# A change to a kernel

A Trainium2 kernel in raw Bass. Each change is traced through the code before it is run; then its result is given, and at the end why.

## The inputs

From the reference program:

~~~python
kernel_name = 'mk_adaln_ffn_d1_seqx_r4_560e10'
~~~

The reference program's inputs, by name, type and shape:

~~~text
x: float32 [16, 256, 256]
condB_zX: float32 [16]
condB_zY: float32 [16]
condB_zR: float32 [16]
L0_ffn_ln1_w: float32 [256]
L0_ffn_ln1_b: float32 [256]
L0_ffn_in_proj_w: float32 [768, 256]
L0_ffn_in_proj_b: float32 [768]
L0_ffn_out_proj_w: float32 [256, 256]
L0_ffn_out_proj_b: float32 [256]
L0_ffn_ln2_w: float32 [256]
L0_ffn_ln2_b: float32 [256]
L0_ffn_router_w: float32 [8, 256]
L0_ffn_w1: float32 [8, 256, 512]
L0_ffn_w2: float32 [8, 512, 256]
~~~

## The kernel

This version passes the check below. Parts that the changes do not touch are left out, as marked.

~~~python
from contextlib import ExitStack
import concourse.bass as bass
from concourse import mybir
P = 128
F32 = mybir.dt.float32
F32R = mybir.dt.float32r
BF16 = mybir.dt.bfloat16
I32 = mybir.dt.int32
U32 = mybir.dt.uint32
ALU = mybir.AluOpType
ACT = mybir.ActivationFunctionType
AX = mybir.AxisListType.X
EPS = 1e-5
def adaln_moe_block(nc, x, zX, zY, zR, ln1_w, ln1_b, in_w, in_b, out_w, out_b, ln2_w, ln2_b,
                    router_w, w1, w2, out):
    S, B, H = x.shape
    NH, D = 16, H // 16
    E, _, F = w1.shape
    HC, FC = H // P, F // P
    G = B // P * S
    ENDS = (5, 9, 13, 18, 23, 28, G)
    GROUPS = [range(a, b) for a, b in zip((0,) + ENDS, ENDS)]
    NG = len(GROUPS)
    GMAX = max(len(r) for r in GROUPS)
    FIRST = [0] + [2 * e - (E - 1) for e in ENDS[:-1]] + [2 * G + E - 1]
    ALL = FIRST[NG]
    TMAX = max(b - a for a, b in zip(FIRST, FIRST[1:]))
    CAP = G * P + P
    ROW = H + 1 + E
    RING = 16
    NX = 6
    NY = 4
    SCALE = float(D) ** -0.5
    DU = 6
    TP = 4
    NPV = 3
    ctx = ExitStack()
    with ctx:
        def sb(name, shape, dt=F32):
            return ctx.enter_context(nc.sbuf_tensor(name, shape, dt))
        def psum(name):
            return ctx.enter_context(nc.psum_tensor(name, [P, 512], F32))
        def sem(name):
            return ctx.enter_context(nc.semaphore(name))
        def pair(name):
            return [sem(f"{name}{i}") for i in range(2)]
        xs_d = nc.dram_tensor("xs_d", [E * (CAP + P), ROW], F32).ap()
# ... lines 48 to 71 left out
        du = sb("du", [P, DU, H])
# ... lines 73 to 76 left out
        h2T = sb("h2T", [P, HC, P])
        q = sb("q", [P, 2, H])
        qk_prod = sb("qk_prod", [P, 2, TP * H])
        pv_prod = sb("pv_prod", [P, NPV, TP * H])
        sc = sb("sc", [P, 2, NH * S])
        pr = sb("pr", [P, 2, NH * S])
        x1 = sb("x1", [P, 2, H])
        small = sb("small", [P, 64])
        rs = sb("rs", [P, 128])
        tt = sb("tt", [P, 2, TMAX, E])
        tf = sb("tf", [P, 3, TMAX])
        junk = sb("junk", [P, 2])
        mv = sb("mv", [P, 2, 2])
        rstd = sb("rstd", [P, 3])
        logits = sb("logits", [P, G, E])
        top8 = sb("top8", [P, G, 8])
        idx8 = sb("idx8", [P, G, 8], U32)
        idxf = sb("idxf", [P, 2, GMAX])
        smalli = sb("smalli", [P, 8], I32)
        chosen = sb("chosen", [P, GMAX * E], BF16)
# ... lines 97 to 109 left out
        b_tr, b_qk, b_v, b_at, b_x, b_h, b_t, b_y = [psum(n) for n in
            ("b_tr", "b_qk", "b_v", "b_at", "b_x", "b_h", "b_t", "b_y")]
        names = """const_ready params_in z_in win_in bias_in wT_ready wT_sb wr_sb bias_split bias_lo_in alpha_ready
            w1_in w2_in
            sums_ready scaled du_ready stats1 stats2 rstd1 rstd2 xhat1 xhat2 hT_ready hT_sb h2T_ready h2T_sb
            qkv_ready qk_sb v_sb sc_ready exp_ready pv_piece pv_used aT_sb o_ready x1_ready lg_ready lg_sb
            rt_sub rt_exp rt_m rt_cum rt_cum_sb slots_ready tab_ready pre_ready
            x_tr xT_sb h_ready gelu_done hT2_ready hmT_sb y_ready y_sb y_added pre_done
            dve_chain pool_chain""".split()
        s = {n: sem(n) for n in names}
        x_in, x1_added = [pair(n) for n in ("x_in", "x1_added")]
        xin_in = [sem(f"xin_in{i}") for i in range(NX)]
        scattered = [sem(f"scattered{i}") for i in range(NG)]
        NCOPY = 4
        copied = [sem(f"copied{i}") for i in range(NCOPY)]
        wraw = kv[:, 0:8, :]
        wrraw = kv[0:E, 16, :]
        braw = kv[0:1, 17:21, :]
        blo = pv_prod[0:1, 0, :].bitcast(F32R)
        NPIECE = [(g % S) // TP + 1 for g in range(G)]
        PIECES = [sum(NPIECE[:g]) for g in range(G + 1)]
        NPLACES = 2 + S // TP
        ROUTE = {GROUPS[r][-1] + 3: r for r in range(NG - 1)}
        PER = 3
        SCATTER = {}
        for g, r in ROUTE.items():
            for i, step in enumerate(GROUPS[r]):
                SCATTER[g + 2 + i // PER, i % PER] = step
        PLACES = {0: (), 1: (0,), 2: (0, 1), 3: (0, 1, 2), 4: (0, 0, 1, 2)}
        LATER = {1: (2,), 2: (3, 4), 3: (2, 3, 4)}
        WANT = [0] * 10 + [1, 1, 1, 2, 2, 2, 2] + [2, 1, 1, 1, 1, 1, 2, 2] + [2, 2, 2, 2, 2, 2, 2, 2, 2, 2]
        def group_of(j):
            return [r for r in range(NG) if j >= FIRST[r]][-1]
        def scattered_by(r):
            return max([g for (g, n), step in SCATTER.items() if step == GROUPS[r][-1]] + [G + 3 if r == NG - 1 else 0])
        SLOTS = {(g, n): [] for g in range(-3, G + 3) for n in range(NPLACES)}
        at = -1
        for g in range(G + 3):
            for n in (PLACES if g != S else LATER)[WANT[g]]:
                if scattered_by(group_of(max(at + 3, 0))) < g:
                    SLOTS[g, n].append(at)
                    at += 1
        LEFT = range(at, ALL)
        TAIL = FIRST[NG - 1]
        def projected_late(g):
            return g > S
        def diffused_late(g):
            return g >= S
        W1_FROM = 1
        W2_FROM = 3
        def runs(g0, n):
            out, g = [], g0
            while g < g0 + n:
                k = min(g0 + n - g, RING - g % RING)
                out.append((g, g % RING, k))
                g += k
            return out
        def done_in(g):
            return [j for n in range(NPLACES) for j in SLOTS.get((g, n), ()) if j >= 1]
        def half_of(g):
            return g // S, g % S
        block = ctx.enter_context(nc.Block())
        @block.sync
        def _(sp):
            def col(a):
                return a.rearrange("(k p) -> p k", p=P)
            for i, a in enumerate((zX, zY, zR)):
                sp.dma_start(z[:, i, :], a.rearrange("(o n) -> o n", o=1).to_broadcast([P, S])).then_inc(s["z_in"], 16)
            def load(g):
                c, p = half_of(g)
                i = g % 2
                if g >= 2:
                    sp.wait_ge(s["du_ready"], g - 1)
                sp.dma_start(xp[:, i, 1:H + 1], x[p, c * P:(c + 1) * P, :]).then_inc(x_in[i], 16)
                up, dn = xud[:, i, 0, :], xud[:, i, 1, :]
                if c == 0:
                    sp.dma_start(up[0:1, :], x[p, 1:2, :]).then_inc(x_in[i], 16)
                    sp.dma_start(up[1:P, :], x[p, 0:P - 1, :]).then_inc(x_in[i], 16)
                    sp.dma_start(dn, x[p, 1:P + 1, :]).then_inc(x_in[i], 16)
                else:
                    sp.dma_start(up, x[p, c * P - 1:(c + 1) * P - 1, :]).then_inc(x_in[i], 16)
                    sp.dma_start(dn[0:P - 1, :], x[p, c * P + 1:(c + 1) * P, :]).then_inc(x_in[i], 16)
                    sp.dma_start(dn[P - 1:P, :], x[p, B - 2:B - 1, :]).then_inc(x_in[i], 16)
            load(0)
            sp.dma_start(braw[:, 0:3, :], in_b.rearrange("(o t h) -> o t h", o=1, h=H)).then_inc(s["bias_in"], 16)
            sp.dma_start(braw[:, 3:4, :], out_b.rearrange("(o t h) -> o t h", o=1, h=H)).then_inc(s["bias_in"], 16)
            sp.dma_start(wraw[:, 0:6, :], in_w.rearrange("(t p) h -> p t h", p=P)).then_inc(s["win_in"], 16)
            sp.dma_start(wraw[:, 6:8, :], out_w.rearrange("(t p) h -> p t h", p=P)).then_inc(s["win_in"], 16)
            sp.dma_start(wrraw, router_w).then_inc(s["win_in"], 16)
            load(1)
            for i, a in enumerate((ln1_w, ln1_b, ln2_w, ln2_b)):
                sp.dma_start(ln[:, i, :], col(a), allow_slow_non_contiguous=True).then_inc(s["params_in"], 16)
            sp.wait_ge(s["bias_split"], 2)
            sp.dma_start(bias[1:2, :].bitcast(F32), blo.bitcast(F32)).then_inc(s["bias_lo_in"], 16)
            def copy_x(i):
                n = S * B // NCOPY
                sp.dma_start(out_rows[i * n:(i + 1) * n, :],
                             x.rearrange("s b h -> (s b) h")[i * n:(i + 1) * n, :]).then_inc(copied[i], 16)
            def tile_in(j):
                if j in FIRST:
                    r = group_of(j)
                    sp.wait_ge(s["tab_ready"], r + 1)
                    sp.wait_ge(scattered[r], 32 * len(GROUPS[r]))
                    if r == NG - 1:
                        sp.wait_ge(s["pre_done"], 16 * E)
                if j >= NX:
                    sp.wait_ge(s["y_added"], 16 * (j - NX + 1))
                row = sp.value_load(tabr[0:1, j:j + 1], min_val=0, max_val=E * CAP - P)
                sp.dma_start(xin[:, j % NX, :], xs_d[bass.ds(row, P), :]).then_inc(xin_in[j % NX], 16)
            def slot(j):
                if j == -1:
                    tile_in(0)
                    tile_in(1)
                if j + 3 < ALL:
                    tile_in(j + 3)
            def place(g, n):
                for j in SLOTS[g, n]:
                    slot(j)
            for g in range(-3, G + 3):
                if 2 <= g + 4 < G:
                    load(g + 4)
                if 0 <= g - W1_FROM < E:
                    e = g - W1_FROM
                    sp.dma_start(w1_s[:, e * HC * F:(e + 1) * HC * F].rearrange("p (k f) -> p k f", k=HC),
                                 w1[e].rearrange("(k p) f -> p k f", p=P)).then_inc(s["w1_in"], 16)
                if 0 <= g - W2_FROM < E:
                    e = g - W2_FROM
# ... lines 237 to 240 left out
                for n in range(NPLACES):
                    place(g, n)
            for j in LEFT:
                slot(j)
            for i in range(NCOPY):
                sp.wait_ge(copied[i], 16)
            for i in range(2):
                sp.wait_ge(x1_added[i], 16 * (G // 2))
            sp.wait_ge(s["y_added"], 16 * ALL)
        @block.gpsimd
        def _(pool):
            links = [0]
            def link(ins):
                links[0] += 1
                ins.then_inc(s["pool_chain"], 1)
                pool.wait_ge(s["pool_chain"], links[0])
            link(pool.memset(rstd[:, 2:3], -0.5))
            link(pool.memset(ident[:, :], 0.0))
            pool.affine_select(out=ident[:, :], in_=ident[:, :], compare_op=ALU.not_equal, fill=1.0, base=0,
                               pattern=[[-1, P]], channel_multiplier=1).then_inc(s["const_ready"], 1)
            pool.wait_ge(s["z_in"], 16 * 3)
            link(pool.tensor_tensor(alpha[:, 0, :], z[:, 0, :], z[:, 1, :], ALU.add))
            link(pool.tensor_scalar(alpha[:, 0, :], alpha[:, 0, :], -2.0, None, ALU.mult))
            link(pool.tensor_tensor(alpha[:, 0, :], alpha[:, 0, :], z[:, 2, :], ALU.add))
            pool.tensor_scalar(alpha[:, 1, :], z[:, 2, :], -1.0, None, ALU.mult).then_inc(s["alpha_ready"], 1)
            def later_constants():
                link(pool.memset(ones_b[:, :], 1.0))
                pool.affine_select(out=lower[:, :], in_=ones_b[:, :], compare_op=ALU.is_gt, fill=0.0, base=0,
                                   pattern=[[1, P]], channel_multiplier=-1).then_inc(s["const_ready"], 1)
                pool.memset(ones_r[:, :].bitcast(F32), 1.0).then_inc(s["const_ready"], 1)
                links_of = [pool.iota(iota_i[:, 0:TMAX], [[1, TMAX]], base=0, channel_multiplier=0),
                            pool.iota(iota_i[:, TMAX:TMAX + E], [[CAP, E]], base=P, channel_multiplier=0),
                            pool.iota(iota_i[:, TMAX + E:TMAX + 2 * E], [[CAP, E]], base=P - 1, channel_multiplier=-1),
                            pool.iota(iota_i[:, TMAX + 2 * E:TMAX + 3 * E], [[P, E]], base=E * CAP, channel_multiplier=1),
                            pool.iota(iota_i[:, TMAX + 3 * E:TMAX + 3 * E + 1], [[1, 1]], base=0, channel_multiplier=1),
                            pool.iota(idt[:, :].rearrange("p (c s) -> p c s", c=G // S), [[P, G // S], [B, S]], base=0,
                                      channel_multiplier=1)]
                link(links_of[-1])
                link(pool.memset(zrow[:, :], 0.0))
                pool.tensor_copy(iota_f[:, :], iota_i[:, :])
                pool.tensor_copy(zrow[:, H:H + 1].bitcast(I32), idt[:, 0:1]).then_inc(s["const_ready"], 1)
            def neighbours(g):
                i = g % 2
                pool.wait_ge(x_in[i], 64 * (g // 2 + 1))
                link(pool.tensor_copy(xp[:, i, 0:H + 2:H + 1], xp[:, i, 2:H:H - 3]))
                link(pool.tensor_tensor(xud[:, i, 0, :], xud[:, i, 0, :], xud[:, i, 1, :], ALU.add))
                pool.tensor_tensor(xud[:, i, 1, :], xp[:, i, 0:H], xp[:, i, 2:H + 2], ALU.add).then_inc(s["sums_ready"], 1)
            def diffuse(g):
                i = g % 2
                d = du[:, g % DU, :]
                pool.wait_ge(s["scaled"], 3 * (g + 1))
                link(pool.tensor_tensor(d, d, xp[:, i, 1:H + 1], ALU.mult))
                link(pool.tensor_tensor(d, d, xud[:, i, 0, :], ALU.add))
                pool.tensor_tensor(d, d, xud[:, i, 1, :], ALU.add).then_inc(s["du_ready"], 1)
            def deviation(g, k):
                pool.wait_ge(s[("stats1", "stats2")[k]], g + 1)
                link(pool.tensor_scalar(rstd[:, k:k + 1], mv[:, k, 1:2], EPS, None, ALU.add))
                pool.tensor_tensor(rstd[:, k:k + 1], rstd[:, k:k + 1], rstd[:, 2:3], ALU.pow).then_inc(s[("rstd1", "rstd2")[k]], 1)
            def scatter(g):
                r = [r for r in range(NG) if g in GROUPS[r]][0]
                if g == GROUPS[r][0]:
                    pool.wait_ge(s["slots_ready"], r + 1)
                for k in range(2):
                    pool.indirect_dma_start(xs_d, bass.IndirectOffsetOnAxis(ap=slot_row[:, k, g:g + 1], axis=0),
                                            ring[:, g % RING, :], None).then_inc(scattered[r], 16)
            def prefix():
                pool.wait_ge(s["pre_ready"], 1)
                for e in range(E):
                    pool.indirect_dma_start(xs_d, bass.IndirectOffsetOnAxis(ap=pre_row[:, e:e + 1], axis=0),
                                            zrow[:, :], None).then_inc(s["pre_done"], 16)
            def add_x1(g):
                c, p = half_of(g)
                pool.wait_ge(s["x1_ready"], g + 1)
                if c == 0 and p % (S // NCOPY) == 0:
                    pool.wait_ge(copied[p // (S // NCOPY)], 16)
                pool.dma_start(out[p, c * P:(c + 1) * P, :], x1[:, g % 2, :], accum_op=ALU.add).then_inc(x1_added[g % 2], 16)
            def add_y(j):
                pool.wait_ge(s["y_sb"], j + 1)
                if j in FIRST:
                    for i in range(2):
                        pool.wait_ge(x1_added[i], 16 * len([g for g in range(ENDS[group_of(j)]) if g % 2 == i]))
                if j >= 1:
                    pool.wait_ge(s["y_added"], 16 * j)
                pool.indirect_dma_start(out_rows, bass.IndirectOffsetOnAxis(ap=xin[:, j % NX, H:H + 1].bitcast(U32), axis=0),
                                        y[:, j % NY, :], None, compute_op=ALU.add).then_inc(s["y_added"], 16)
            def scatter_at(g, n):
                if (g, n) in SCATTER:
                    scatter(SCATTER[g, n])
            for g in range(-3, G + 3):
                if 0 <= g + 2 < G:
                    deviation(g + 2, 0)
                for j in done_in(g - 1):
                    add_y(j - 1)
                scatter_at(g, 0)
                if g + 3 < G:
                    neighbours(g + 3)
                scatter_at(g, 1)
                if 0 <= g - 2 < G:
                    deviation(g - 2, 1)
                    add_x1(g - 2)
                if g + 3 < G:
                    diffuse(g + 3)
                if g == -3:
                    later_constants()
                if g == list(ROUTE)[0] + 3:
                    prefix()
                scatter_at(g, 2)
            left = [j - 1 for j in done_in(G + 2)] + list(range(LEFT[0] - 1, ALL))
            while left[0] < LEFT[1]:
                add_y(left.pop(0))
            for g in GROUPS[NG - 1]:
                scatter(g)
            for j in left:
                add_y(j)
        @block.scalar
        def _(act):
            def flat(t):
                return t[:, :, :].rearrange("p k b -> p (k b)")
            def scale(g):
                i, p = g % 2, g % S
                if g == 0:
                    act.wait_ge(s["alpha_ready"], 1)
                if g >= DU:
                    act.wait_ge(s["x1_ready"], g - DU + 1)
                act.wait_ge(x_in[i], 64 * (g // 2 + 1))
                act.activation(du[:, g % DU, :], xp[:, i, 1:H + 1], ACT.Identity, bias=alpha[:, 0, p:p + 1],
                               scale=alpha[:, 1, p:p + 1]).then_inc(s["scaled"], 1)
                act.wait_ge(s["sums_ready"], g + 1)
                act.activation(xud[:, i, 0, :], xud[:, i, 0, :], ACT.Copy, scale=z[:, 1, p:p + 1]).then_inc(s["scaled"], 1)
                act.activation(xud[:, i, 1, :], xud[:, i, 1, :], ACT.Copy, scale=z[:, 0, p:p + 1]).then_inc(s["scaled"], 1)
            def affine(dst, bank, k):
                for c in range(HC):
                    ins = act.activation(dst[:, c * P:(c + 1) * P], bank[:, c * P:(c + 1) * P], ACT.Identity,
                                         scale=ln[:, 2 * k, c:c + 1], bias=ln[:, 2 * k + 1, c:c + 1])
                return ins
            def setup():
                act.wait_ge(s["bias_in"], 32)
                act.activation(bias[0:1, :], braw.rearrange("o a h -> o (a h)"), ACT.Copy).then_inc(s["bias_split"], 1)
                for k in range(HC):
                    qk_bank, vo_bank = ((b_x, b_h), (b_t, b_y))[k]
                    act.wait_ge(s["wT_ready"], 2 * k + 1)
                    act.activation(wqkv[:, k, 0:2 * H], qk_bank[:, :], ACT.Copy).then_inc(s["wT_sb"], 1)
                    act.wait_ge(s["wT_ready"], 2 * k + 2)
                    act.activation(wqkv[:, k, 2 * H:3 * H], vo_bank[:, 0:H], ACT.Copy).then_inc(s["wT_sb"], 1)
                    act.activation(wo[:, k, :], vo_bank[:, H:2 * H], ACT.Copy).then_inc(s["wT_sb"], 1)
                act.wait_ge(s["wT_ready"], 5)
                act.activation(wr[:, :], b_at[:, 0:HC * E], ACT.Copy).then_inc(s["wr_sb"], 1)
            def turned_in(j):
                act.wait_ge(s["x_tr"], j + 1)
                affine(xT, b_x, 1).then_inc(s["xT_sb"], 1)
            def gelu(j):
                act.wait_ge(s["h_ready"], j + 1)
                act.activation(hm[:, :], b_h[:, :], ACT.Gelu).then_inc(s["gelu_done"], 1)
            def turned_h(j):
                act.wait_ge(s["hT2_ready"], j + 1)
                act.activation(hmT[:, :], b_t[:, :], ACT.Copy).then_inc(s["hmT_sb"], 1)
            def result(j):
                if j in FIRST:
                    act.wait_ge(s["tab_ready"], group_of(j) + 1)
                e = act.value_load(tab[0:1, j:j + 1], min_val=0, max_val=E - 1)
                act.wait_ge(s["y_ready"], j + 1)
                if j >= NY:
                    act.wait_ge(s["y_added"], 16 * (j - NY + 1))
                act.activation(y[:, j % NY, :], b_y[:, 0:H], ACT.Copy,
                               scale=xin[:, j % NX, bass.ds(e + (H + 1), 1)]).then_inc(s["y_sb"], 1)
            def slot(j):
                if j == -1:
                    turned_in(0)
                else:
                    turned_h(j)
                if 0 <= j - 1 < TAIL:
                    result(j - 1)
                if j + 1 < ALL:
                    gelu(j + 1)
                if j + 2 < ALL:
                    turned_in(j + 2)
            def place(g, n):
                for j in SLOTS[g, n]:
                    slot(j)
            def exponentials(g):
                n = NH * (g % S + 1)
                act.wait_ge(s["sc_ready"], g + 1)
                act.activation(pr[:, g % 2, 0:n], sc[:, g % 2, 0:n], ACT.Exp, scale=SCALE).then_inc(s["exp_ready"], 1)
            def queries_keys(g):
                p = g % S
                act.wait_ge(s["qkv_ready"], g + 1)
                act.activation(q[:, g % 2, :], b_qk[:, 0:H], ACT.Copy).then_inc(s["qk_sb"], 1)
                if p == 0 and g > 0:
                    act.wait_ge(s["sc_ready"], g)
                act.activation(kv[:, p, :], b_qk[:, H:2 * H], ACT.Copy).then_inc(s["qk_sb"], 1)
            def values(g):
                if g == S:
                    act.wait_ge(s["pv_piece"], PIECES[S - 1] + 1)
                act.activation(kv[:, S + g % S, :], b_v[:, 0:H], ACT.Copy).then_inc(s["v_sb"], 1)
            def odds(r):
                n = len(GROUPS[r])
                act.wait_ge(s["rt_sub"], r + 1)
                act.activation(odd[:, 0:n * E], odd[:, 0:n * E], ACT.Exp).then_inc(s["rt_exp"], 1)
            act.wait_ge(s["alpha_ready"], 1)
            act.activation(junk[:, 1:2], alpha[:, 0, 0:1], ACT.Copy)
            for g in range(-3, G + 3):
                if 0 <= g - 2 < G:
                    act.wait_ge(s["pv_used"], PIECES[g - 1])
                    if g - 2 >= 1:
                        act.wait_ge(s["o_ready"], g - 2)
                    act.activation(flat(aT), b_at[:, 0:H], ACT.Copy).then_inc(s["aT_sb"], 1)
                if g - 3 >= 0:
                    act.wait_ge(s["h2T_ready"], g - 2)
                    if g - 3 >= 1:
                        act.wait_ge(s["lg_ready"], g - 3)
                    affine(flat(h2T), b_tr, 1).then_inc(s["h2T_sb"], 1)
                if g == -3:
                    scale(0)
                    setup()
                if 0 <= g - 1 < G:
                    exponentials(g - 1)
                if g - 1 in ROUTE:
                    odds(ROUTE[g - 1])
                if 0 < g + 3 < G and not diffused_late(g):
                    scale(g + 3)
                if g >= 0 and SLOTS[g, 0] and g < G:
                    act.activation(junk[:, 0:1], junk[:, 1:2], ACT.Gelu)
                if g == S:
                    values(S)
                if 0 <= g + 1 < G:
                    queries_keys(g + 1)
# ... lines 467 to 471 left out
                    if g == -2:
                        act.wait_ge(s["params_in"], 16 * 4)
                    if g + 2 >= 1:
                        act.wait_ge(s["qkv_ready"], g + 2)
                    affine(flat(hT), b_tr, 0).then_inc(s["hT_sb"], 1)
                place(g, 1)
                if 0 < g + 3 < G and diffused_late(g):
                    scale(g + 3)
                if g - 3 >= 0:
                    act.wait_ge(s["lg_ready"], g - 2)
                    act.activation(logits[:, g - 3, :], b_tr[:, H:H + E], ACT.Copy).then_inc(s["lg_sb"], 1)
                for n in range(2, NPLACES):
                    place(g, n)
            slot(LEFT[0])
# ... lines 486 to 489 left out
        def _(dve):
            count = [0]
            def tick(ins):
                count[0] += 1
                ins.then_inc(s["dve_chain"], 1)
                return count[0]
            def need(n):
                dve.wait_ge(s["dve_chain"], n)
            def link(ins):
                need(tick(ins))
            def spread(col, n, m):
                return col.rearrange("p (n o) -> p n o", o=1).to_broadcast([P, n, m])
            dve.wait_ge(s["bias_split"], 1)
            dve.tensor_tensor(blo, braw.rearrange("o a h -> o (a h)"), bias[0:1, :].bitcast(F32),
                              ALU.subtract).then_inc(s["bias_split"], 1)
            def unit(src, g, k):
                dve.wait_ge(s[("rstd1", "rstd2")[k]], g + 1)
                if k == 0 and g >= 2:
                    dve.wait_ge(s["hT_ready"], g - 1)
                if k == 1 and g >= RING:
                    r = [r for r in range(NG) if g - RING in GROUPS[r]][0]
                    dve.wait_ge(scattered[r], 32 * len(GROUPS[r]))
                dst = hn[:, g % 2, :] if k == 0 else ring[:, g % RING, 0:H]
                dve.tensor_scalar(dst, src, mv[:, k, 0:1], rstd[:, k:k + 1], ALU.subtract,
                                  ALU.mult).then_inc(s[("xhat1", "xhat2")[k]], 1)
            def result(j):
                if j in FIRST:
                    dve.wait_ge(s["tab_ready"], group_of(j) + 1)
                e = dve.value_load(tab[0:1, j:j + 1], min_val=0, max_val=E - 1)
                dve.wait_ge(s["y_ready"], j + 1)
                dve.wait_ge(s["y_added"], 16 * (j - NY + 1))
                dve.tensor_scalar(y[:, j % NY, :], b_y[:, 0:H], xin[:, j % NX, bass.ds(e + (H + 1), 1)],
                                  live[:, j - TAIL:j - TAIL + 1], ALU.mult, ALU.mult).then_inc(s["y_sb"], 1)
            def top(g):
                dve.wait_ge(s["lg_sb"], g + 1)
                n = tick(dve.max(top8[:, g, :], logits[:, g, :]))
                return n, g
            def top_index(n_g):
                n, g = n_g
                need(n)
                return tick(dve.max_index(idx8[:, g, :], top8[:, g, :], logits[:, g, :]))
            def route_a(r, last):
                g0, n = GROUPS[r][0], len(GROUPS[r])
                ohv = oh[:, :, 0:n * E].rearrange("p k (g e) -> p k g e", e=E)
# ... lines 534 to 539 left out
                link(last)
                dve.tensor_tensor(chosen[:, 0:n * E], oh[:, 0, 0:n * E], oh[:, 1, 0:n * E], ALU.add).then_inc(s["rt_m"], 1)
                dve.tensor_tensor(odd[:, 0:n * E].rearrange("p (g e) -> p g e", e=E), logits[:, g0:g0 + n, :],
                                  top8[:, g0:g0 + n, 0:1].to_broadcast([P, n, E]), ALU.subtract).then_inc(s["rt_sub"], 1)
            base, done, acc, top_of, s8, l8 = [rs[:, 16 * i:16 * i + E + 1] for i in range(6)]
            cnt, full, d8, col = [rs[:, 96 + 8 * i:104 + 8 * i] for i in range(4)]
            def counted(r):
                n = len(GROUPS[r])
                dve.wait_ge(s["rt_cum"], r + 1)
                dve.tensor_copy(sums[:, 0:(n + 1) * E], b_at[:, 0:(n + 1) * E]).then_inc(s["rt_cum_sb"], 1)
            def counts_from_zero():
                dve.memset(done[:, 0:E], 0.0)
                dve.memset(acc[:, :], 0.0)
                dve.memset(top_of[:, :], 1.0)
                link(dve.tensor_copy(base[:, 0:E], ebase))
            def weigh(r):
                g0, n = GROUPS[r][0], len(GROUPS[r])
                A = odd[:, 0:n * E].rearrange("p (g e) -> p g e", e=E)
# ... lines 558 to 622 left out
                    link(dve.tensor_tensor(tf[:, 2, 0:m], tf[:, 2, 0:m], tf[:, 1, 0:m], ALU.min))
                    dve.tensor_copy(row, tf[:, 2, 0:m])
                    link(dve.tensor_tensor(tf[:, 1, 0:m], tf[:, 1, 0:m], tf[:, 2, 0:m], ALU.subtract))
                    dve.tensor_scalar(live[:, 0:m], tf[:, 1, 0:m], iota_p, None, ALU.is_le)
                need(te)
                dve.tensor_copy(tab[:, FIRST[r]:FIRST[r + 1]], tf[:, 0, 0:m]).then_inc(s["tab_ready"], 1)
            for g in range(-3, G + 3):
                T = g % S + 1
                aggregated = False
                def stats():
                    dve.wait_ge(s["du_ready"], g + 3)
                    return tick(dve.bn_stats(small[:, 48:54], du[:, (g + 2) % DU, :]))
                def aggregate(st):
                    need(st)
                    if g + 2 >= 1:
                        dve.wait_ge(s["xhat1"], g + 2)
                    dve.bn_aggr(mv[:, 0, :], small[:, 48:54]).then_inc(s["stats1"], 1)
                if 0 <= g < G:
                    scv = sc[:, g % 2, 0:NH * T].rearrange("p (n t) -> p n t", t=T)
                    dve.wait_ge(s["qk_sb"], 2 * (g + 1))
                    if g >= 2:
                        dve.wait_ge(s["exp_ready"], g - 1)
                    made, summed = [], []
                    def multiply(m):
                        t0, t1 = m * TP, min(T, m * TP + TP)
                        if m >= 2:
                            need(summed[m - 2])
                        made.append(tick(dve.tensor_tensor(
                            qk_prod[:, m % 2, 0:(t1 - t0) * H].rearrange("p (t h) -> p t h", h=H),
                            q[:, g % 2, :].rearrange("p (o h) -> p o h", o=1).to_broadcast([P, t1 - t0, H]),
                            kv[:, t0:t1, :], ALU.mult)))
                    def add_up(m):
                        t0, t1 = m * TP, min(T, m * TP + TP)
                        need(made[m])
                        summed.append(tick(dve.tensor_reduce(
                            scv.rearrange("p n t -> p t n")[:, t0:t1, :],
                            qk_prod[:, m % 2, 0:(t1 - t0) * H].rearrange("p (t n d) -> p t n d", n=NH, d=D), AX, ALU.add)))
                    for m in range(NPIECE[g]):
                        multiply(m)
                        if m == 0 and g + 2 < G:
                            st = stats()
                        if m >= 1:
                            add_up(m - 1)
                        if m == 1 and g + 2 < G:
                            aggregate(st)
                            aggregated = True
                    add_up(NPIECE[g] - 1)
                if 0 <= g + 2 < G and not aggregated:
                    aggregate(st if g >= 0 else stats())
                if 0 <= g < G:
                    need(summed[-1])
                    link(dve.tensor_reduce(small[:, 0:NH], scv, AX, ALU.max))
                    dve.tensor_tensor(scv, scv, spread(small[:, 0:NH], NH, T), ALU.subtract).then_inc(s["sc_ready"], 1)
                if 0 <= g - 2 < G:
                    dve.wait_ge(s["o_ready"], g - 1)
                    if g - 2 >= 2:
                        dve.wait_ge(x1_added[g % 2], 16 * ((g - 2) // 2))
                    dve.tensor_tensor(x1[:, g % 2, :], du[:, (g - 2) % DU, :], b_at[:, H:2 * H], ALU.add).then_inc(s["x1_ready"], 1)
                if g - 1 in ROUTE:
                    counted(ROUTE[g - 1])
                if 0 <= g + 2 < G:
                    unit(du[:, (g + 2) % DU, :], g + 2, 0)
                st = None
                if 0 <= g - 2 < G:
                    dve.wait_ge(s["x1_ready"], g - 1)
                    st = tick(dve.bn_stats(small[:, 54:60], x1[:, g % 2, :]))
                v = g - 1
                T = v % S + 1
                if 0 <= v < G:
                    dve.wait_ge(s["exp_ready"], v + 1)
                    prv = pr[:, v % 2, 0:NH * T].rearrange("p (n t) -> p n t", t=T)
                    total = tick(dve.tensor_reduce(small[:, 16:16 + NH], prv, AX, ALU.add))
                    if st:
                        need(st)
                        if g - 2 >= 1:
                            dve.wait_ge(s["xhat2"], g - 2)
                        dve.bn_aggr(mv[:, 1, :], small[:, 54:60]).then_inc(s["stats2"], 1)
                        st = None
                    need(total)
                    total = tick(dve.reciprocal(small[:, 32:32 + NH], small[:, 16:16 + NH]))
                    ordered = top(g - 4) if 0 <= g - 4 and g - 1 not in ROUTE else None
                    need(total)
                    total = tick(dve.tensor_tensor(prv, prv, spread(small[:, 32:32 + NH], NH, T), ALU.mult))
                    if ordered:
                        top_index(ordered)
                    need(total)
                    dve.wait_ge(s["v_sb"], v + 1)
                    def value_products(m):
                        t0, t1 = m * TP, min(T, m * TP + TP)
                        at = PIECES[v] + m
                        if at >= NPV:
                            dve.wait_ge(s["pv_used"], at - NPV + 1)
                        dve.tensor_tensor(pv_prod[:, at % NPV, 0:(t1 - t0) * H].rearrange("p (t n d) -> p t n d", n=NH, d=D),
                                                kv[:, S + t0:S + t1, :].rearrange("p t (n d) -> p t n d", d=D),
                                                pr[:, v % 2, 0:NH * T].rearrange("p (n t o) -> p t n o", t=T, o=1)[:, t0:t1, :, :].to_broadcast([P, t1 - t0, NH, D]),
                                          ALU.mult).then_inc(s["pv_piece"], 1)
                    for m in range(NPIECE[v]):
                        value_products(m)
                if st:
                    need(st)
                    dve.wait_ge(s["xhat2"], g - 2)
                    dve.bn_aggr(mv[:, 1, :], small[:, 54:60]).then_inc(s["stats2"], 1)
                if 0 <= g - 2 < G:
                    unit(x1[:, g % 2, :], g - 2, 1)
                for step in ([g - 4, g - 3] if g == G + 1 else [g - 3] if g in ROUTE or g > G + 1 else []):
                    last = top_index(top(step))
                if g in ROUTE:
                    if ROUTE[g] == 0:
                        dve.wait_ge(s["const_ready"], 4)
                        counts_from_zero()
                    route_a(ROUTE[g], last)
# ... lines 734 to 741 left out
        def _(pe):
# ... lines 743 to 752 left out
            def turn_in(j, i, loads):
                pe.wait_ge(xin_in[i], loads * 16)
                if j >= 1:
                    pe.wait_ge(s["xT_sb"], j)
                for k in range(HC):
                    mm = pe.transpose(b_x[:, k * P:(k + 1) * P], xin[:, i, k * P:(k + 1) * P], ident[:, :])
                mm.then_inc(s["x_tr"], 1)
            def expert(j):
                return pe.value_load(tab[0:1, j:j + 1], min_val=0, max_val=E - 1)
            def up(j, e):
                pe.wait_ge(s["xT_sb"], j + 1)
                for k in range(HC):
                    mm = pe.matmul(b_h[:, :], xT[:, k * P:(k + 1) * P], w1_s[:, bass.ds(e * (HC * F) + k * F, F)],
                                   start=(k == 0), stop=(k == HC - 1))
                mm.then_inc(s["h_ready"], 1)
            def turn_h(j):
                pe.wait_ge(s["gelu_done"], j + 1)
                for k in range(FC):
                    mm = pe.transpose(b_t[:, k * P:(k + 1) * P], hm[:, k * P:(k + 1) * P], ident[:, :])
                mm.then_inc(s["hT2_ready"], 1)
# ... lines 773 to 780 left out
            def next_expert(j):
                if j in FIRST:
                    pe.wait_ge(s["tab_ready"], group_of(j) + 1)
                return expert(j)
            loaded = {}
            def slot(j):
                if j == -1:
                    pe.wait_ge(s["w1_in"], 16 * E)
                    pe.wait_ge(s["w2_in"], 16 * E)
                    turn_in(0, 0, 1)
                if j >= 0 and j not in loaded:
                    loaded[j] = expert(j)
                if j + 1 < ALL:
                    e_next = loaded[j + 1] = next_expert(j + 1)
                if j >= 0:
                    turn_h(j)
                if j + 1 < ALL:
                    up(j + 1, e_next)
                if j + 2 < ALL:
                    turn_in(j + 2, (j + 2) % NX, (j + 2) // NX + 1)
                if j >= 0:
                    down(j, loaded.pop(j))
# ... lines 803 to 809 left out
            def place(g, n):
                for j in SLOTS[g, n]:
                    slot(j)
# ... lines 813 to 846 left out
            for g in range(-2, G + 3):
# ... lines 848 to 874 left out
                if 0 <= v < G:
                    T = v % S + 1
# ... lines 877 to 900 left out
_INS = ["x", "condB_zX", "condB_zY", "condB_zR", "L0_ffn_ln1_w", "L0_ffn_ln1_b", "L0_ffn_in_proj_w",
        "L0_ffn_in_proj_b", "L0_ffn_out_proj_w", "L0_ffn_out_proj_b", "L0_ffn_ln2_w", "L0_ffn_ln2_b",
        "L0_ffn_router_w", "L0_ffn_w1", "L0_ffn_w2"]
def kernel(**inputs):
# ... lines 905 to 909 left out
    for name in _INS:
        a = np.ascontiguousarray(inputs[name])
        arrays[f"in_{name}_dram"] = a
        args.append(nc.dram_tensor(f"in_{name}_dram", a.shape, mybir.dt.from_np(a.dtype), kind="ExternalInput").ap())
    out = nc.dram_tensor("out_dram", inputs["x"].shape, F32, kind="ExternalOutput").ap()
# ... lines 915 to 918 left out
~~~

## The check

Each version is built for the chip and then run in the instruction-level simulator with its race detector on. The run must end, and the outputs must be finite and agree with the reference within bounds. A version can fail by a data race, a semaphore race, a deadlock, NaN or inf, wrong values, a read of memory that it has not written, or a refusal by the build. The simulator fills memory that was never written with NaN and refuses most reads of bytes that still belong to an earlier tile.

## Change 1, to the kernel above

~~~diff
--- before.py
+++ after.py
@@ -31,7 +31,8 @@
     NX = 6
     NY = 4
     SCALE = float(D) ** -0.5
-    DU = 6
+    DU = 7
+    AHEAD = 4
     TP = 4
     NPV = 3
     ctx = ExitStack()
@@ -80,14 +81,15 @@
         pv_prod = sb("pv_prod", [P, NPV, TP * H])
         sc = sb("sc", [P, 2, NH * S])
         pr = sb("pr", [P, 2, NH * S])
-        x1 = sb("x1", [P, 2, H])
+        x1 = sb("x1", [P, 4, H])
         small = sb("small", [P, 64])
         rs = sb("rs", [P, 128])
         tt = sb("tt", [P, 2, TMAX, E])
         tf = sb("tf", [P, 3, TMAX])
         junk = sb("junk", [P, 2])
-        mv = sb("mv", [P, 2, 2])
-        rstd = sb("rstd", [P, 3])
+        mv = sb("mv", [P, 2, 2, 2])
+        rstd = sb("rstd", [P, 2, 2])
+        power = sb("power", [P, 1])
         logits = sb("logits", [P, G, E])
         top8 = sb("top8", [P, G, 8])
         idx8 = sb("idx8", [P, G, 8], U32)
@@ -117,7 +119,8 @@
             x_tr xT_sb h_ready gelu_done hT2_ready hmT_sb y_ready y_sb y_added pre_done
             dve_chain pool_chain""".split()
         s = {n: sem(n) for n in names}
-        x_in, x1_added = [pair(n) for n in ("x_in", "x1_added")]
+        x_in = pair("x_in")
+        x1_added = [sem(f"x1_added{i}") for i in range(4)]
         xin_in = [sem(f"xin_in{i}") for i in range(NX)]
         scattered = [sem(f"scattered{i}") for i in range(NG)]
         NCOPY = 4
@@ -129,8 +132,8 @@
         NPIECE = [(g % S) // TP + 1 for g in range(G)]
         PIECES = [sum(NPIECE[:g]) for g in range(G + 1)]
         NPLACES = 2 + S // TP
-        ROUTE = {GROUPS[r][-1] + 3: r for r in range(NG - 1)}
-        PER = 3
+        ROUTE = {GROUPS[r][-1] + 4: r for r in range(NG - 1)}
+        PER = 2
         SCATTER = {}
         for g, r in ROUTE.items():
             for i, step in enumerate(GROUPS[r]):
@@ -142,7 +145,7 @@
             return [r for r in range(NG) if j >= FIRST[r]][-1]
         def scattered_by(r):
             return max([g for (g, n), step in SCATTER.items() if step == GROUPS[r][-1]] + [G + 3 if r == NG - 1 else 0])
-        SLOTS = {(g, n): [] for g in range(-3, G + 3) for n in range(NPLACES)}
+        SLOTS = {(g, n): [] for g in range(-AHEAD, G + 3) for n in range(NPLACES)}
         at = -1
         for g in range(G + 3):
             for n in (PLACES if g != S else LATER)[WANT[g]]:
@@ -225,9 +228,9 @@
             def place(g, n):
                 for j in SLOTS[g, n]:
                     slot(j)
-            for g in range(-3, G + 3):
-                if 2 <= g + 4 < G:
-                    load(g + 4)
+            for g in range(-AHEAD, G + 3):
+                if 2 <= g + AHEAD + 1 < G:
+                    load(g + AHEAD + 1)
                 if 0 <= g - W1_FROM < E:
                     e = g - W1_FROM
                     sp.dma_start(w1_s[:, e * HC * F:(e + 1) * HC * F].rearrange("p (k f) -> p k f", k=HC),
@@ -244,8 +247,8 @@
                 slot(j)
             for i in range(NCOPY):
                 sp.wait_ge(copied[i], 16)
-            for i in range(2):
-                sp.wait_ge(x1_added[i], 16 * (G // 2))
+            for i in range(4):
+                sp.wait_ge(x1_added[i], 16 * (G // 4))
             sp.wait_ge(s["y_added"], 16 * ALL)
         @block.gpsimd
         def _(pool):
@@ -254,7 +257,7 @@
                 links[0] += 1
                 ins.then_inc(s["pool_chain"], 1)
                 pool.wait_ge(s["pool_chain"], links[0])
-            link(pool.memset(rstd[:, 2:3], -0.5))
+            link(pool.memset(power[:, :], -0.5))
             link(pool.memset(ident[:, :], 0.0))
             pool.affine_select(out=ident[:, :], in_=ident[:, :], compare_op=ALU.not_equal, fill=1.0, base=0,
                                pattern=[[-1, P]], channel_multiplier=1).then_inc(s["const_ready"], 1)
@@ -294,8 +297,9 @@
                 pool.tensor_tensor(d, d, xud[:, i, 1, :], ALU.add).then_inc(s["du_ready"], 1)
             def deviation(g, k):
                 pool.wait_ge(s[("stats1", "stats2")[k]], g + 1)
-                link(pool.tensor_scalar(rstd[:, k:k + 1], mv[:, k, 1:2], EPS, None, ALU.add))
-                pool.tensor_tensor(rstd[:, k:k + 1], rstd[:, k:k + 1], rstd[:, 2:3], ALU.pow).then_inc(s[("rstd1", "rstd2")[k]], 1)
+                i = g % 2
+                link(pool.tensor_scalar(rstd[:, k, i:i + 1], mv[:, k, i, 1:2], EPS, None, ALU.add))
+                pool.tensor_tensor(rstd[:, k, i:i + 1], rstd[:, k, i:i + 1], power[:, :], ALU.pow).then_inc(s[("rstd1", "rstd2")[k]], 1)
             def scatter(g):
                 r = [r for r in range(NG) if g in GROUPS[r]][0]
                 if g == GROUPS[r][0]:
@@ -313,12 +317,12 @@
                 pool.wait_ge(s["x1_ready"], g + 1)
                 if c == 0 and p % (S // NCOPY) == 0:
                     pool.wait_ge(copied[p // (S // NCOPY)], 16)
-                pool.dma_start(out[p, c * P:(c + 1) * P, :], x1[:, g % 2, :], accum_op=ALU.add).then_inc(x1_added[g % 2], 16)
+                pool.dma_start(out[p, c * P:(c + 1) * P, :], x1[:, g % 4, :], accum_op=ALU.add).then_inc(x1_added[g % 4], 16)
             def add_y(j):
                 pool.wait_ge(s["y_sb"], j + 1)
                 if j in FIRST:
-                    for i in range(2):
-                        pool.wait_ge(x1_added[i], 16 * len([g for g in range(ENDS[group_of(j)]) if g % 2 == i]))
+                    for i in range(4):
+                        pool.wait_ge(x1_added[i], 16 * len([g for g in range(ENDS[group_of(j)]) if g % 4 == i]))
                 if j >= 1:
                     pool.wait_ge(s["y_added"], 16 * j)
                 pool.indirect_dma_start(out_rows, bass.IndirectOffsetOnAxis(ap=xin[:, j % NX, H:H + 1].bitcast(U32), axis=0),
@@ -326,25 +330,28 @@
             def scatter_at(g, n):
                 if (g, n) in SCATTER:
                     scatter(SCATTER[g, n])
-            for g in range(-3, G + 3):
-                if 0 <= g + 2 < G:
-                    deviation(g + 2, 0)
-                for j in done_in(g - 1):
-                    add_y(j - 1)
+            neighbours(0)
+            for g in range(-AHEAD, G + 3):
+                adds = [j - 1 for j in done_in(g - 1)]
+                for j in adds[:1]:
+                    add_y(j)
+                if g + AHEAD < G:
+                    diffuse(g + AHEAD)
+                if g == -AHEAD:
+                    later_constants()
                 scatter_at(g, 0)
-                if g + 3 < G:
-                    neighbours(g + 3)
-                scatter_at(g, 1)
+                if g + AHEAD + 1 < G:
+                    neighbours(g + AHEAD + 1)
+                if 0 <= g + 3 < G:
+                    deviation(g + 3, 0)
+                for j in adds[1:]:
+                    add_y(j)
                 if 0 <= g - 2 < G:
                     deviation(g - 2, 1)
                     add_x1(g - 2)
-                if g + 3 < G:
-                    diffuse(g + 3)
-                if g == -3:
-                    later_constants()
                 if g == list(ROUTE)[0] + 3:
                     prefix()
-                scatter_at(g, 2)
+                scatter_at(g, 1)
             left = [j - 1 for j in done_in(G + 2)] + list(range(LEFT[0] - 1, ALL))
             while left[0] < LEFT[1]:
                 add_y(left.pop(0))
@@ -438,7 +445,7 @@
                 act.activation(odd[:, 0:n * E], odd[:, 0:n * E], ACT.Exp).then_inc(s["rt_exp"], 1)
             act.wait_ge(s["alpha_ready"], 1)
             act.activation(junk[:, 1:2], alpha[:, 0, 0:1], ACT.Copy)
-            for g in range(-3, G + 3):
+            for g in range(-AHEAD, G + 3):
                 if 0 <= g - 2 < G:
                     act.wait_ge(s["pv_used"], PIECES[g - 1])
                     if g - 2 >= 1:
@@ -449,15 +456,15 @@
                     if g - 3 >= 1:
                         act.wait_ge(s["lg_ready"], g - 3)
                     affine(flat(h2T), b_tr, 1).then_inc(s["h2T_sb"], 1)
-                if g == -3:
+                if g == -AHEAD:
                     scale(0)
                     setup()
                 if 0 <= g - 1 < G:
                     exponentials(g - 1)
                 if g - 1 in ROUTE:
                     odds(ROUTE[g - 1])
-                if 0 < g + 3 < G and not diffused_late(g):
-                    scale(g + 3)
+                if 0 < g + AHEAD < G and not diffused_late(g):
+                    scale(g + AHEAD)
                 if g >= 0 and SLOTS[g, 0] and g < G:
                     act.activation(junk[:, 0:1], junk[:, 1:2], ACT.Gelu)
                 if g == S:
@@ -475,8 +482,8 @@
                         act.wait_ge(s["qkv_ready"], g + 2)
                     affine(flat(hT), b_tr, 0).then_inc(s["hT_sb"], 1)
                 place(g, 1)
-                if 0 < g + 3 < G and diffused_late(g):
-                    scale(g + 3)
+                if 0 < g + AHEAD < G and diffused_late(g):
+                    scale(g + AHEAD)
                 if g - 3 >= 0:
                     act.wait_ge(s["lg_ready"], g - 2)
                     act.activation(logits[:, g - 3, :], b_tr[:, H:H + E], ACT.Copy).then_inc(s["lg_sb"], 1)
@@ -510,7 +517,7 @@
                     r = [r for r in range(NG) if g - RING in GROUPS[r]][0]
                     dve.wait_ge(scattered[r], 32 * len(GROUPS[r]))
                 dst = hn[:, g % 2, :] if k == 0 else ring[:, g % RING, 0:H]
-                dve.tensor_scalar(dst, src, mv[:, k, 0:1], rstd[:, k:k + 1], ALU.subtract,
+                dve.tensor_scalar(dst, src, mv[:, k, g % 2, 0:1], rstd[:, k, g % 2:g % 2 + 1], ALU.subtract,
                                   ALU.mult).then_inc(s[("xhat1", "xhat2")[k]], 1)
             def result(j):
                 if j in FIRST:
@@ -626,17 +633,23 @@
                     dve.tensor_scalar(live[:, 0:m], tf[:, 1, 0:m], iota_p, None, ALU.is_le)
                 need(te)
                 dve.tensor_copy(tab[:, FIRST[r]:FIRST[r + 1]], tf[:, 0, 0:m]).then_inc(s["tab_ready"], 1)
-            for g in range(-3, G + 3):
+            for g in range(-AHEAD, G + 3):
                 T = g % S + 1
                 aggregated = False
                 def stats():
-                    dve.wait_ge(s["du_ready"], g + 3)
-                    return tick(dve.bn_stats(small[:, 48:54], du[:, (g + 2) % DU, :]))
+                    dve.wait_ge(s["du_ready"], g + 4)
+                    if g + 3 >= 1:
+                        dve.wait_ge(s["stats1"], g + 3)
+                    return tick(dve.bn_stats(small[:, 48:54], du[:, (g + 3) % DU, :]))
                 def aggregate(st):
                     need(st)
-                    if g + 2 >= 1:
+                    if g + 3 >= 2:
                         dve.wait_ge(s["xhat1"], g + 2)
-                    dve.bn_aggr(mv[:, 0, :], small[:, 48:54]).then_inc(s["stats1"], 1)
+                    dve.bn_aggr(mv[:, 0, (g + 3) % 2, :], small[:, 48:54]).then_inc(s["stats1"], 1)
+                if 0 <= g - 3 < G:
+                    unit(x1[:, (g - 3) % 4, :], g - 3, 1)
+                if 0 <= g + 2 < G:
+                    unit(du[:, (g + 2) % DU, :], g + 2, 0)
                 if 0 <= g < G:
                     scv = sc[:, g % 2, 0:NH * T].rearrange("p (n t) -> p n t", t=T)
                     dve.wait_ge(s["qk_sb"], 2 * (g + 1))
@@ -659,15 +672,15 @@
                             qk_prod[:, m % 2, 0:(t1 - t0) * H].rearrange("p (t n d) -> p t n d", n=NH, d=D), AX, ALU.add)))
                     for m in range(NPIECE[g]):
                         multiply(m)
-                        if m == 0 and g + 2 < G:
+                        if m == 0 and g + 3 < G:
                             st = stats()
                         if m >= 1:
                             add_up(m - 1)
-                        if m == 1 and g + 2 < G:
+                        if m == 1 and g + 3 < G:
                             aggregate(st)
                             aggregated = True
                     add_up(NPIECE[g] - 1)
-                if 0 <= g + 2 < G and not aggregated:
+                if 0 <= g + 3 < G and not aggregated:
                     aggregate(st if g >= 0 else stats())
                 if 0 <= g < G:
                     need(summed[-1])
@@ -675,17 +688,16 @@
                     dve.tensor_tensor(scv, scv, spread(small[:, 0:NH], NH, T), ALU.subtract).then_inc(s["sc_ready"], 1)
                 if 0 <= g - 2 < G:
                     dve.wait_ge(s["o_ready"], g - 1)
-                    if g - 2 >= 2:
-                        dve.wait_ge(x1_added[g % 2], 16 * ((g - 2) // 2))
-                    dve.tensor_tensor(x1[:, g % 2, :], du[:, (g - 2) % DU, :], b_at[:, H:2 * H], ALU.add).then_inc(s["x1_ready"], 1)
+                    if g - 2 >= 4:
+                        dve.wait_ge(x1_added[(g - 2) % 4], 16 * ((g - 2) // 4))
+                        dve.wait_ge(s["xhat2"], g - 5)
+                    dve.tensor_tensor(x1[:, (g - 2) % 4, :], du[:, (g - 2) % DU, :], b_at[:, H:2 * H], ALU.add).then_inc(s["x1_ready"], 1)
                 if g - 1 in ROUTE:
                     counted(ROUTE[g - 1])
-                if 0 <= g + 2 < G:
-                    unit(du[:, (g + 2) % DU, :], g + 2, 0)
                 st = None
                 if 0 <= g - 2 < G:
                     dve.wait_ge(s["x1_ready"], g - 1)
-                    st = tick(dve.bn_stats(small[:, 54:60], x1[:, g % 2, :]))
+                    st = tick(dve.bn_stats(small[:, 54:60], x1[:, (g - 2) % 4, :]))
                 v = g - 1
                 T = v % S + 1
                 if 0 <= v < G:
@@ -694,17 +706,17 @@
                     total = tick(dve.tensor_reduce(small[:, 16:16 + NH], prv, AX, ALU.add))
                     if st:
                         need(st)
-                        if g - 2 >= 1:
-                            dve.wait_ge(s["xhat2"], g - 2)
-                        dve.bn_aggr(mv[:, 1, :], small[:, 54:60]).then_inc(s["stats2"], 1)
+                        if g - 2 >= 2:
+                            dve.wait_ge(s["xhat2"], g - 3)
+                        dve.bn_aggr(mv[:, 1, g % 2, :], small[:, 54:60]).then_inc(s["stats2"], 1)
                         st = None
                     need(total)
                     total = tick(dve.reciprocal(small[:, 32:32 + NH], small[:, 16:16 + NH]))
-                    ordered = top(g - 4) if 0 <= g - 4 and g - 1 not in ROUTE else None
+                    ordered = top(g - 4) if 0 <= g - 4 else None
                     need(total)
                     total = tick(dve.tensor_tensor(prv, prv, spread(small[:, 32:32 + NH], NH, T), ALU.mult))
                     if ordered:
-                        top_index(ordered)
+                        last = top_index(ordered)
                     need(total)
                     dve.wait_ge(s["v_sb"], v + 1)
                     def value_products(m):
@@ -720,11 +732,9 @@
                         value_products(m)
                 if st:
                     need(st)
-                    dve.wait_ge(s["xhat2"], g - 2)
-                    dve.bn_aggr(mv[:, 1, :], small[:, 54:60]).then_inc(s["stats2"], 1)
-                if 0 <= g - 2 < G:
-                    unit(x1[:, g % 2, :], g - 2, 1)
-                for step in ([g - 4, g - 3] if g == G + 1 else [g - 3] if g in ROUTE or g > G + 1 else []):
+                    dve.wait_ge(s["xhat2"], g - 3)
+                    dve.bn_aggr(mv[:, 1, g % 2, :], small[:, 54:60]).then_inc(s["stats2"], 1)
+                for step in ([g - 4, g - 3] if g == G + 1 else [g - 3] if g > G + 1 else []):
                     last = top_index(top(step))
                 if g in ROUTE:
                     if ROUTE[g] == 0:
~~~

### Trace

1. Hunks, in order.
- `DU` 6→7 and a new `AHEAD = 4`: the `du` ring grows and the diffusion lead grows by one step.
- `x1` goes to 4 slots; `mv` and `rstd` get a parity index; `power` is new.
- `x1_added` becomes 4 semaphores.
- `ROUTE` key moves from last+3 to last+4; `PER` 3→2. Both shape `SCATTER`, `scattered_by`, `SLOTS` and `LEFT`.
- `SLOTS` keys and the sync, gpsimd, scalar and vector loops start at -4; sync loads `g + 5`; the final waits use `G // 4`.
- gpsimd: `power` memset, parity in `deviation`, `x1[:, g % 4, :]`, loop reordered, `scatter_at(g, 2)` removed.
- scalar: `scale(g + AHEAD)`.
- vector: stats of step g+3, `unit` calls moved to the head of the trip, x1 and mv waits changed, `top` for g-4 on every trip from 4 to G.

2. Constants. `half_of` and `load` handle c of 0 or 1 only, so B = 256 and G = 2S. `WANT` has 10+7+8+10 = 35 entries and is indexed up to G+2, so G is at most 32. `ENDS` puts 28 before G, so G is above 28. S = 16 and G = 32 fit (`braw` sits at 17:21 of `kv`). Groups are 0-4, 5-8, 9-12, 13-17, 18-22, 23-27, 28-31, so NG = 7.

3. x1 slots. `add_x1(g)` reads slot g%4 and increments `x1_added[g % 4]`. The vector write of step g-2 waits `16 * ((g - 2) // 4)`: at g=6, step 4, slot 0, 16, which is step 0's add. The new `wait_ge(s["xhat2"], g - 5)` at g=6 is 1, so step 0's late `unit` has read the slot. The final wait, 16*8 on each semaphore, matches 32 steps over 4 slots.

4. mv and rstd by parity. `bn_aggr` for step g+3 waits `xhat1 >= g + 2`, so step g+1, which has the same parity, has been normalised. For k=1 step g-2 waits `xhat2 >= g - 3`, so step g-4 is done. Does the pool overwrite `rstd` too early? `deviation` waits on the `stats` increment, which follows that same wait. `small[:, 48:54]` is rewritten after `wait_ge(s["stats1"], g + 3)`. `small[:, 54:60]` is rewritten after `unit(g-3, 1)`, whose `rstd2` wait implies that the earlier `stats2` arrived. `power` is memset with a `link` before any use. These are ordered.

5. First trips of the diffusion. Pool: `neighbours(0)`, then at g=-4 `diffuse(0)`, `later_constants()`, `neighbours(1)`. Scalar's g=-4 `scale(0)` needs `sums_ready` 1, given by the hoisted `neighbours(0)`. Scalar at g=-3 runs `scale(1)`, needing `sums_ready` 2 from the pool's g=-4. Sync at g=-3 issues `load(2)`, which waits `du_ready` 1. No cycle appears. Does `neighbours(2)` overwrite `xud` slot 0 early? It waits on `x_in[0]` 128, which follows `load(2)`, which follows `du_ready` 1.

6. `du` with 7 slots. `scale(g)` on scalar trip g-4 waits `x1_ready >= g - 6`, which is step g-7, made on vector trip g-5. This is the same one-trip lag as before. On vector trip g, `stats` waits `du_ready >= g + 4`, produced by `diffuse(g+3)` on pool trip g-1. `unit(g+2, 0)` needs `deviation(g+2, 0)` from pool trip g-1. `unit(g-3, 1)` needs `deviation(g-3, 1)`, also pool trip g-1. All lead in the right direction.

7. `top`. Trips 4 to 32 take step g-4 (0 to 28); g=33 takes 29 and 30; g=34 takes 31. At a route trip, for instance g=8, `ordered` covers step 4, the last of group 0, and `last` is bound before `route_a`. All 32 steps are covered.

8. `SCATTER` by hand: `SCATTER[g + 2 + i // PER, i % PER] = step`. `ROUTE` is {8:0, 12:1, 16:2, 21:3, 26:4, 31:5}.
- r=0: (10,0)=0, (10,1)=1, (11,0)=2, (11,1)=3, (12,0)=4.
- r=3: (23,0), (23,1), (24,0), (24,1), (25,0)=17.
- r=4: (28,0) to (30,0)=22.
- r=5: (33,0)=23, (33,1)=24, (34,0)=25, (34,1)=26, (35,0)=27.
Is a trip 35 ever run? The gpsimd loop is `for g in range(-AHEAD, G + 3)`, so its last trip is 34. Key (35,0) is never looked up. In the earlier code r=5 had key 30 and three per trip, ending at (33,1).

9. Is step 27 scattered elsewhere? The tail runs `for g in GROUPS[NG - 1]: scatter(g)`, which is 28 to 31 only. `scatter` has no other printed caller, and each engine's body issues its own queue, so `scatter(27)` is never issued. `scattered[5]` then receives 4 steps × 2 DMAs × 16 = 128.

10. Who waits for it? `tile_in(j)` at j = `FIRST[5]` has `sp.wait_ge(scattered[r], 32 * len(GROUPS[r]))`, which is 160 for five steps. `scattered[5]` stops at 128. The Trainium skill's DMA page has a completion add 16, so no partial count closes the gap.

11. Is that wait reached? `scattered_by(5)` is 35, and `scattered_by(...) < g` fails for every g up to 34, so `at` stops at `FIRST[5] - 3`. `LEFT` starts there, and sync's first `slot(j)` of `LEFT` calls `tile_in(j + 3)`, i.e. `tile_in(FIRST[5])`. Sync blocks; `xin_in`, `x_tr`, `h_ready`, `y_ready` and `y_sb` for those tiles never come, and the pool waits in `add_y`. If G were 30, the pool loop would end still earlier, so the finding does not rest on G = 32.

12. Remaining places. The `ring` reuse waits for groups 0 to 3 only (g-16 at most 15); group 3 is scattered by trip 25, before `unit(29, 1)` on trip 32. `prefix()` falls at g=11. The left-out `weigh`, `router` and `count_tokens` bodies are not visible; no fault is taken from them.

13. Weighing. The parity and slot rotations each close on a printed wait. The missing scatter is certain on every schedule: sync waits for 160 where 128 is the most that arrives. Nothing before that point was found to race or to give bad values. The forecast is a hang at the first tile of group 5.

Verdict before the run: it deadlocks (chance of passing: 3 in 100).

### Result

The version deadlocked.

~~~text
DeadlockException: Deadlock detected!
simulate(): machine quiescent with 8 timeline(s) still parked — deadlock:
  Core 0: SP is stuck at I-835 (EventSemaphore, just before kernel.py:220): scattered5 (Sem175) is 128 and must be >= 160. Everything found on this core that adds to it has run; PL I-2428 (DMACopy, kernel.py:308) is the last in program order.
  Core 0: PE is stuck at I-11059 (EventSemaphore, just before kernel.py:768): xin_in3 (Sem167) is 96 and must be >= 112. SP I-849 (DMACopy, kernel.py:221) would add 16, but comes 5 instructions after I-835, where SP is stuck; 5 more instructions would add to it.
  Core 0: ACT is stuck at I-4448 (Activation, kernel.py:380): x_tr (Sem146) is 39 and must be >= 40. PE I-11061 (Matmult, kernel.py:768) would add 1, but comes 2 instructions after I-11059, where PE is stuck; 31 more instructions would add to it.
  Core 0: DVE is stuck at I-7021 (EventSemaphore, just before kernel.py:528): y_ready (Sem152) is 37 and must be >= 50. PE I-11083 (Matmult, kernel.py:788) would add 1, but comes 11 instructions after I-11059, where PE is stuck; 33 more instructions would add to it.
  Core 0: PL is stuck at I-2490 (EventSemaphore, just before kernel.py:328): y_sb (Sem153) is 37 and must be >= 38. ACT I-4469 (Activation, kernel.py:411) would add 1, but comes 8 instructions after I-4448, where ACT is stuck; 33 more instructions would add to it.
~~~

## Trying a fix

Steps 8 to 11 found this fault: SP's line, scattered5 at 128 against 160, is key (35, 0), step 27, never issued by Pool. A repair must issue that scatter; doing so after the trip loop keeps the change's PER and ROUTE. No other key passes trip 34.

~~~diff
--- before.py
+++ after.py
@@ -353,4 +353,7 @@
                     prefix()
                 scatter_at(g, 1)
+            for trip, n in SCATTER:
+                if trip >= G + 3:
+                    scatter(SCATTER[trip, n])
             left = [j - 1 for j in done_in(G + 2)] + list(range(LEFT[0] - 1, ALL))
             while left[0] < LEFT[1]:
~~~

Step 27's two scatters bring scattered5 to 160, so SP can load the first tile of group 5. They follow step 23's slots_ready wait and precede every remaining add_y, so Pool cannot block before them. Ring slot 11 has no later writer. The new risk is in the tail, which the hang cut off: a race or wrong values could still show there, but its printed waits close, so a pass is likely. Chance of passing: 88 in 100.

The patched version passed the check.

The run confirms that the tail was race-free and correct in the simulator once step 27 is scattered; the patched version was not run on a chip. The patch cures the fault: both missing DMAs are issued and the awaited count is untouched. It gives up no part of the change, though these two scatters now follow all of trip 34's Pool work. Restoring `PER = 3` with a third scatter place would end at trip 34 instead, undoing part of it.

## Why change 1 failed

A wait for at least a count ends only if the program issues increments that reach it; here each key of `SCATTER` must be one that the Pool loop looks up, or its step must be scattered by other code. Before the change, routing at last + 3 with `PER = 3` ended this group at (33,1), inside the loop. A chip would hang as well: the missing DMAs are absent from the program, and no schedule can supply them.

The trace in hindsight. The forecast was right, and steps 8 to 10 decided it. The message also fixes what the trace left open: DVE waiting for `y_ready` 50 puts `FIRST[6]` at 49, hence E = 8 and `FIRST[5]` = 39, which matches `x_tr` stuck at 39 and `xin_in3` awaiting 112.

Step 11 is false in one detail. `at` does not reach `FIRST[5] - 3` = 36: the places that `WANT` gives run out at trip 34 with `at` = 33. So `LEFT` starts at 33, SP's first `slot(j)` of `LEFT` calls `tile_in(36)`, still in group 4, and it is the fourth, `slot(36)`, that calls `tile_in(39)` and blocks. The place of the hang and the verdict are unchanged.

Step 2 inferred S = 16 and G = 32 from `WANT` and `ENDS`; step 11 argued that a smaller G would not save the version. Step 12 took nothing from the left-out bodies. That the parity and four-slot rotations are ordered was argued from printed waits; the patched version, which keeps them, passes the simulator.

To carry over. When a change delays work placed in a table by (trip, place) or puts fewer items in each trip, compute the last key of each group in the table and check that the loop looks it up or that other code issues that work. Compare the increments actually issued with the count awaited.
